# A change to a kernel

A Trainium2 kernel in raw Bass. Each change is traced through the code before it is run; then its result is given, and at the end why.

## The inputs

The reference program's inputs, by name, type and shape:

~~~text
x: float32 [16, 256, 256]
cond_256: float32 [16, 64]
cond_64: float32 [16, 64]
mask_SxS_bk1: bool [256, 256]
L0_cond_input_basis: float32 [64, 256]
L0_cond_mode_to_rank: float32 [64, 64]
L0_cond_output_basis: float32 [64, 256]
L1_cond_Wq: float32 [256, 256]
L1_cond_Wk: float32 [256, 256]
L1_cond_Wv: float32 [256, 256]
L1_cond_Wo: float32 [256, 256]
L1_cond_g1w: float32 [256, 64]
L1_cond_g1b: float32 [256]
L1_cond_b1w: float32 [256, 64]
L1_cond_b1b: float32 [256]
L1_cond_g2w: float32 [256, 64]
L1_cond_g2b: float32 [256]
L1_cond_b2w: float32 [256, 64]
L1_cond_b2b: float32 [256]
L1_cond_gate_w: float32 [1024, 256]
L1_cond_hid_w: float32 [1024, 256]
L1_cond_out_w: float32 [256, 1024]
L2_cond_Wqkv: float32 [768, 256]
L2_cond_bqkv: float32 [768]
L2_cond_Wout: float32 [256, 256]
L2_cond_bout: float32 [256]
L2_cond_Wc1: float32 [256, 320]
L2_cond_bc1: float32 [256]
L2_cond_Wc2: float32 [16, 256]
L2_cond_bc2: float32 [16]
L2_cond_We1: float32 [256, 64]
L2_cond_be1: float32 [256]
L2_cond_We2: float32 [256, 256]
L2_cond_be2: float32 [256]
L2_cond_ln_g: float32 [256]
L2_cond_ln_b: float32 [256]
L3_cond_Wq: float32 [256, 256]
L3_cond_Wk: float32 [256, 256]
L3_cond_Wv: float32 [256, 256]
L3_cond_Wo: float32 [256, 256]
L3_cond_rms_scale: float32 [256]
L3_cond_Wc: float32 [512, 64]
L3_cond_bc: float32 [512]
~~~

## The kernel

This version passes the check below. Parts that the changes do not touch are left out, as marked.

~~~python
import math
from contextlib import ExitStack
import numpy as np
import concourse.bass as bass
from concourse import mybir
F32 = mybir.dt.float32
F32R = mybir.dt.float32r
BF16 = mybir.dt.bfloat16
ALU = mybir.AluOpType
ACT = mybir.ActivationFunctionType
AX = mybir.AxisListType.X
P = 128
NBATCH, S, D = 16, 256, 256
H, HD = 16, 16
TC, DC = S // P, D // P
C = 64
HC = C // 2
# ... lines 18 to 20 left out
HG = 4
NG = H // HG
HW = 32
QUADS = P // HW
TB = S // HW
# ... lines 26 to 48 stand in the diff
ONCE = {"ortho": -33.5, "top": -30.3, "shares": -26.5}
# ... lines 50 to 56 stand in the diff
class Event:
    def __init__(self, sem, per, base=0):
        self.sem, self.per, self.base = sem, per, base
    def at(self, b, k):
        return b * self.per + (k + self.base)
    def after(self, batches):
        return Event(self.sem, self.per, self.base + batches * self.per)
class Ring:
    def __init__(self, sem, banks):
        self.sem, self.banks, self.index, self.read = sem, banks, {}, []
    def add(self, use, event, b, k):
        self.index[use] = len(self.read)
        self.read.append((event, b, k))
    def bank(self, *use):
        return self.banks[self.index[use] % len(self.banks)]
    def wait_filled(self, eng, *use):
        eng.wait_ge(self.sem, self.index[use] + 1)
        return self.bank(*use)
    def wait_free(self, pe, *use):
        u = self.index[use] - len(self.banks)
        if u >= 0:
            event, b, k = self.read[u]
# ... lines 79 to 88 stand in the diff
            out += [(slot + i / 1000, what, 2 * u + i) for u, slot in enumerate(at) for i in range(2)]
        elif isinstance(at, tuple):
            out += [(slot, what, k) for k, slot in enumerate(at)]
# ... lines 92 to 103 left out
def probs_buffers():
    ring, place, before, last = list(range(PBUF)), {}, {}, {}
# ... lines 106 to 114 left out
def cond_resid_kernel(nc, ins, out):
    with ExitStack() as ctx:
        def sb(name, shape, dt=F32):
            return ctx.enter_context(nc.sbuf_tensor(name, shape, dt))
        def sem(name):
            return ctx.enter_context(nc.semaphore(name))
        banks = [ctx.enter_context(nc.psum_tensor(f"bank{i}", [P, 512], F32)) for i in range(8)]
        pv_bank, acc_bank = banks[6], banks[7]
        n_probs = PBUF * TC * S
        work = sb("work", [P, n_probs + 4 * S + HMBUF * S])
        probs = work[:, 0:n_probs + MORE * TC * S].rearrange("p (h t s) -> p h t s", h=PBUF + MORE, t=TC)
        place, before = probs_buffers()
# ... lines 127 to 138 left out
        setup, ffn, setup_late = Carver(work), Carver(work), Carver(yt[:, :, :].rearrange("p c s -> p (c s)"))
        ffn.at = n_probs
        ot_raw = sb("ot_raw", [P, NG, S])
        setup_more = Carver(ot_raw[:, :, :].rearrange("p g s -> p (g s)"))
        ident = sb("ident", [P, P])
        ident_bf = sb("ident_bf", [P, P], BF16)
        below = setup([HC, HC])
        ones = sb("ones", [P, P])
        raw, raw_t, raw_t2 = setup([C, C]), setup([HC, C]), setup([HC, C])
        cond_a = sb("cond_a", [CA, NBATCH])
        cond_w = setup([CA, 10, P])
        we1 = setup([CA, D])
# ... lines 151 to 163 left out
        w_c2 = sb("w_c2", [P, DC, H])
        bqk = sb("bqk", [P, 4])
        bv_rows, bout_rows = sb("bv_rows", [P, D]), sb("bout_rows", [P, D])
        bc2_rows = sb("bc2_rows", [P, H])
        w_mod = setup([CA, 2 * D])
        rms_rows = setup_late([P, D])
        mask_q, mask_k = (setup([P, TC * S // 4]).bitcast(mybir.dt.uint8).rearrange("p (t s) -> p t s", t=TC) for _ in range(2))
        big_q, big_k = sb("big_q", [P, TC, S], BF16), sb("big_k", [P, TC, S], BF16)
        w_c2q = sb("w_c2q", [P, DC, QUADS, HW])
        bc2_q, bc2_col = sb("bc2_q", [P, HW]), sb("bc2_col", [P, HW])
        field = sb("field", [P, TB, HW])
        some_key = sb("some_key", [P, TC])
        half = sb("half", [P, TC])
# ... lines 177 to 184 stand in the diff
        h_rank = sb("h_rank", [P, S])
# ... lines 186 to 193 stand in the diff
        ot = sb("ot", [P, DC, S])
# ... lines 195 to 197 left out
        yn = sb("yn", [P, TC, D])
        th, act1 = ffn([P, 2, S]), ffn([P, 2, S])
        hm = ffn([P, HMBUF, S])
        masked = c1t[:, :, :].bitcast(BF16).rearrange("p a (t s) -> p a t s", t=TC)
        tick = sb("tick", [1, 2])
        ez = c1t[:, 0, :]
        turned_o = ot_raw[:, :, :].rearrange("p (u c) (j w) -> p u c j w", u=DC, w=HW)
# ... lines 205 to 217 left out
        vsum = xn[:, 0, :]
# ... lines 219 to 224 left out
        s_first, s_ld0, s_ld = sem("s_first"), sem("s_ld0"), {n: sem(f"s_ld{n}") for n in LAYERS}
        s_memset = sem("s_memset")
# ... lines 227 to 229 left out
        s_mtr, s_rank, s_tables, s_raw_field, s_var, s_rstd, s_fld, s_fld_t = (sem(f"s_{a}") for a in ("mtr", "rank", "tables", "raw_field", "var", "rstd", "fld", "fld_t"))
# ... lines 231 to 234 left out
        def ev(name, per):
            return Event(sem(name), per)
        x_loaded, h_spec_ok, h_rank_ok, x1_ok = ev("x_loaded", 16), ev("h_spec_ok", 1), ev("h_rank_ok", 1), ev("x1_ok", 1)
        sq1, ms1, inv1, xn_ok = ev("sq1", TC), ev("ms1", 1), ev("inv1", 1), ev("xn_ok", TC)
        y_ok, sq2, ms2, inv2 = ev("y_ok", 1), ev("sq2", TC), ev("ms2", 1), ev("inv2", 1)
        yn_ok, yt_ok, xy_ok = ev("yn_ok", TC), ev("yt_ok", DC), ev("xy_ok", 1)
# ... lines 241 to 252 stand in the diff
                self.n, self.events = n, {}
                def shared(name, per):
                    known = before.events.get(name) if before else None
# ... lines 256 to 275 stand in the diff
                    return [(head, what, self.qk_lo, "qk".index(what) + 1)]
                reader = {"rank": (h_rank_ok, 1), "cond": (x1_ok, 1), "xT": (self.xt, DC),
                          "v": (v_raw if self.n == 2 else self.vp, 1), "coh1": (c1_ok, DC), "coh2": (ez_ok, 1), "sumv": (share_ok, 1), "yT": (yt_ok, DC)}
                return [(head, what, *reader[what])] if what in reader else []
        lay = {}
# ... lines 281 to 283 left out
        for n, what, k, b in schedule("tensor"):
            for ring, name, event, count in lay[n].banks_of(what, k):
                ring.add((n, b, name), event, b, count)
        def run_layers(engine, steps_of):
# ... lines 288 to 293 stand in the diff
        loads0 = [(raw_t, "raw_t"), (raw_t2, "raw_t2"), (cond_a, "cond_a"),
                  (cond_w, "cond_w"), (we1, "we1"), (we2, "we2"), (be2, "be2"), (ln_gb, "ln_gb"), (pe_t, "pe_t"),
                  (w_basis[:, :, 0:C], "w_basis"), (w_outb[0:C, :], "w_outb"), (mask_q, "mask_q"), (mask_k, "mask_k"),
                  (bqk, "bqk"), (w_mod, "w_mod"), (rms_rows, "rms")]
        loads1 = [(wqkvo1, "wqkvo1"), (w_gate, "w_gate"), (w_hid, "w_hid"), (w_down, "w_down"),
                  (w_c1, "w_c1"), (w_c2, "w_c2"), (bv_rows, "bv"), (bout_rows, "bout"), (bc2_rows, "bc2")]
        def start_layers(eng):
            eng.wait_ge(s_ld0, 16 * (len(loads0) + 2))
            eng.wait_ge(s_ld[1], 16 * len(loads1))
        mark = {}
        block = ctx.enter_context(nc.Block())
        @block.vector
        def _(dve):
# ... lines 307 to 311 left out
            def eliminate(name):
                for j in range(HC - 1):
                    part = slice(j, HC + j + 1)
# ... lines 315 to 346 left out
            def once(what):
                if what == "ortho":
# ... lines 349 to 352 left out
                    link(dve.tensor_tensor(sgn[:], mtr[0:C, 0:C], raw[:], ALU.mult))
                    mark["Q"] = count[0]
                    dve.wait_ge(s_sign, 1)
                    link(dve.tensor_scalar(twice[:], banks[4][0:C, 0:1], 0.0, 2.0, ALU.is_ge, ALU.mult))
                    dve.wait_ge(s_ld0, 16 * (len(loads0) + 2))
                    dve.scalar_tensor_tensor(cvec[0:C, RANK, :], cvec[0:C, RANK, :], twice[:], cvec[0:C, RANK, :], ALU.mult, ALU.subtract)\
                        .then_inc(s_rank, 1)
                if what == "top":
                    dve.wait_ge(s_fs, 1)
                    link(dve.tensor_reduce(fs[:, 4:5], banks[6][0:NBATCH, 0:S], AX, ALU.max))
                    dve.tensor_scalar(fs[:, 5:6], fs[:, 4:5], -1.0, None, ALU.mult).then_inc(s_top, 1)
# ... lines 364 to 379 left out
            def steps_of(n):
                L = lay[n]
                def step(what, k, b, par):
# ... lines 383 to 393 left out
                    if what in ("q", "k"):
                        side = "qk".index(what)
# ... lines 396 to 402 left out
                        else:
                            part = slice(DC * side, DC * (side + 1))
                            a = dve.tensor_tensor(qk_lo[:, part, :], bank[:, :].rearrange("p (c s) -> p c s", c=DC), qk_hi[:, part, :], ALU.subtract)
                        a.then_inc(L.qk_lo.sem, 1)
                    if what == "coh3":
# ... lines 408 to 427 stand in the diff
                        dve.scalar_tensor_tensor(lo, top, -1.0, hi, ALU.mult, ALU.subtract).then_inc(L.negs.sem, 1)
                        dve.wait_ge(L.negs.sem, L.negs.at(b, 2 * k + 2))
# ... lines 430 to 436 stand in the diff
                        dve.transpose(ot_raw[:, DC * u:DC * (u + 1), :].rearrange("p c s -> p (c s)"), pv_bank[:, :]).then_inc(L.o_raw.sem, 1)
                    if what == "rz":
                        dve.wait_ge(L.o_raw.sem, L.o_raw.at(b, k + 1))
# ... lines 440 to 446 stand in the diff
                        dve.reciprocal(rz[:, k, :, :], total).then_inc(L.rz.sem, 1)
                    if what == "norm":
# ... lines 449 to 465 stand in the diff
                        dve.tensor_tensor(y[:], acc_bank[:, :].rearrange("p (t d) -> p t d", t=TC), xres[:, b, :, :], ALU.add).then_inc(y_ok.sem, 1)
                    if what == "yn":
# ... lines 468 to 504 left out
        def _(sp):
            for tile, name in loads_first:
                sp.dma_start(tile[:], ins[name]).then_inc(s_first, 16)
            for tile, name in loads0:
                src = ins[name]
                if len(src.shape) == 1:
                    src = rows(name, P)
                sp.dma_start(tile[:], src).then_inc(s_ld0, 16)
            sp.wait_ge(s_memset, 5)
            sp.dma_start(cvec[0:C, SPEC, :], ins["cond_a"][0:C, :]).then_inc(s_ld0, 16)
            sp.dma_start(cvec[0:C, RANK, :], ins["cond_64t"]).then_inc(s_ld0, 16)
            for g in range(NBATCH // 4):
                sp.dma_start(xres[:, 4 * g:4 * (g + 1), :, :], ins["x_t"][4 * g:4 * (g + 1)].rearrange("b p c s -> p b c s")).then_inc(s_xt[g], 16)
            for tile, name in loads1:
# ... lines 519 to 521 left out
                sp.dma_start(tile[:], src).then_inc(s_ld[1], 16)
            def steps_of(n):
# ... lines 524 to 530 stand in the diff
                        sp.dma_start(w_out[2], ins["wqkvo2"][:, 3]).then_inc(s_ld[3], 16)
                        sp.dma_start(wqkvo3, ins["wqkvo3"]).then_inc(s_ld[3], 16)
                    if what == "load" and n == 1:
                        sp.wait_ge(x1_ok.sem, x1_ok.at(b, 0))
                        sp.wait_ge(s_memset, 1)
                        sp.dma_start(x_in[:], ins["x"][b].rearrange("(t p) d -> p t d", p=P)).then_inc(x_loaded.sem, 16)
                    if what == "stack" and n == 1 and b == 0 and k == 0:
# ... lines 538 to 549 stand in the diff
                        sp.wait_ge(L.qk_lo.sem, L.qk_lo.at(b, side + 1))
# ... lines 551 to 557 stand in the diff
                return step
            run_layers("sync", steps_of)
            sp.wait_ge(stored.sem, 16 * NBATCH)
        @block.gpsimd
        def _(pool):
# ... lines 563 to 572 stand in the diff
                    if k:
                        pool.wait_ge(s_memset, k)
                    pool.memset(*clears[k]).then_inc(s_memset, 1)
# ... lines 576 to 595 stand in the diff
            pool.tensor_tensor(fs[:, 3:4], fs[:, 2:3], half[0:NBATCH, 0:1], ALU.pow).then_inc(s_rstd, 1)
# ... lines 597 to 605 left out
            pool.tensor_tensor(mod_rest[:, D:2 * D], mod_rest[:, D:2 * D], rms_rows[:], ALU.mult).then_inc(s_mod_scaled, 1)
            pool.wait_ge(s_mod_scaled, 1)
            pool.tensor_tensor(mod_rest[:, D:2 * D], mod_rest[:, D:2 * D], rms_rows[:], ALU.add).then_inc(s_mod_scaled, 1)
            pool.wait_ge(s_mod_scaled, 2)
# ... lines 610 to 616 stand in the diff
            pool.wait_ge(s_mod_rest, 2)
            root("C")
            pool.wait_ge(s_root, 2)
            def steps_of(n):
                L = lay[n]
                def step(what, k, b, par):
# ... lines 623 to 641 left out
                    if what == "vsum":
# ... lines 643 to 648 left out
                        pool.tensor_tensor(vsum.rearrange("p (h d) -> p h d", h=H), vp[par][:, 0, :, 0:HD], vp[par][:, 1, :, 0:HD], ALU.add).then_inc(vsum_ok.sem, 1)
                    if what == "field":
                        if b == 0:
# ... lines 652 to 666 stand in the diff
                        rsqrt(b, statb, sq3, ms3, inv3, some_key)
# ... lines 668 to 690 left out
                pool.wait_ge(s_coh, DC + 3 + w)
            run_layers("gpsimd", steps_of)
        @block.scalar
        def _(act):
            act.wait_ge(s_ld0, 16 * (len(loads0) + 2))
            act.activation(th_c[:], cond_a[0:C, :], ACT.Tanh, scale=0.5).then_inc(s_tanh, 1)
            act.activation(less[:], cond_a[0:C, :], ACT.Copy, scale=-1.0).then_inc(s_tanh, 1)
            act.wait_ge(s_memset, 5)
            act.wait_ge(s_tanh, 2)
            act.activation(th_c[:], th_c[:], ACT.Identity, scale=-0.5, bias=half[0:C, 0:1]).then_inc(s_tanh, 1)
            act.wait_ge(s_cond, 1)
            act.copy(cvec[:, 0:10, :], banks[4][:, 0:10 * NBATCH].rearrange("p (v b) -> p v b", v=10)).then_inc(s_cvec, 1)
            act.activation(a1[:], banks[5][:, 0:DC * NBATCH].rearrange("p (c b) -> p c b", c=DC), ACT.Relu).then_inc(s_cvec, 1)
            act.copy(ident_bf[:], ident[:]).then_inc(s_tables, 1)
            act.activation(big_q[:], mask_q[:], ACT.Copy, scale=BIG).then_inc(s_tables, 1)
            act.activation(big_k[:], mask_k[:], ACT.Copy, scale=BIG).then_inc(s_tables, 1)
            for t in range(TC):
                act.activation(keys_left[:, t, :], mask_q[:, t, :], ACT.Identity, scale=-1.0, bias=ones[:, 0:1],
                               accum_out=some_key[:, t:t + 1]).then_inc(s_keys, 1)
            act.wait_ge(s_raw_field, 1)
            act.activation(fld[0:NBATCH, 0, :], banks[6][0:NBATCH, 0:D], ACT.Copy, accum_out=fs[:, 0:1]).then_inc(s_mean, 1)
# ... lines 712 to 729 left out
            for half_row in range(2):
                part = slice(D * half_row, D * (half_row + 1))
# ... lines 732 to 748 left out
            def steps_of(n):
                L = lay[n]
                def step(what, k, b, par):
# ... lines 752 to 773 left out
                    if what in ("q", "k"):
                        side = "qk".index(what)
# ... lines 776 to 785 left out
                    if what == "v":
                        bank = head.wait_filled(act, n, b, "v")
                        done = v_raw if n == 2 else L.vp
# ... lines 789 to 795 left out
                    if what == "coh2":
# ... lines 797 to 799 left out
                        act.activation(ez, bank[:, 0:S], ACT.Exp, scale=-1.0, bias=bc2_q[:, 0:1]).then_inc(ez_ok.sem, 1)
                    if what == "sumv":
                        bank = head.wait_filled(act, n, b, "sumv")
# ... lines 803 to 816 stand in the diff
                            act.wait_ge(L.x_new.sem, L.x_new.at(b, 0))
                        else:
                            act.wait_ge(lay[1].x_new.sem, lay[1].x_new.at(NBATCH, 0))
# ... lines 820 to 841 left out
        def _(pe):
            pe.wait_ge(s_first, 16 * len(loads_first))
            pe.matmul(banks[7][0:HC, 0:C], raw[:, 0:HC], raw[:], start=True, stop=True)
            pe.matmul(banks[7][0:HC, C:C + HC], raw[:, HC:C], raw[:, HC:C], start=True, stop=True).then_inc(s_gram, 1)
            pe.wait_ge(s_ld0, 16 * (len(loads0) + 2))
            for v in range(10):
                pe.matmul(banks[4][:, v * NBATCH:(v + 1) * NBATCH], cond_w[:, v, :], cond_a[:], start=True, stop=True)
            for c in range(DC):
                m = pe.matmul(banks[5][:, c * NBATCH:(c + 1) * NBATCH], we1[:, c * P:(c + 1) * P], cond_a[:], start=True, stop=True)
            m.then_inc(s_cond, 1)
            pe.wait_ge(s_memset, 2)
# ... lines 853 to 896 left out
            def steps_of(n):
                L = lay[n]
# ... lines 899 to 916 left out
                def step(what, k, b, par):
# ... lines 918 to 953 left out
                    if what == "coh2":
# ... lines 955 to 958 left out
                        for i in range(DC):
# ... lines 960 to 993 stand in the diff
                        bank = head.wait_free(pe, n, b, "sumv")
                        for quad in range(QUADS):
# ... lines 996 to 1054 left out
    one = np.ones((1, 1), np.float32)
# ... lines 1056 to 1085 left out
def kernel(**inputs):
# ... lines 1087 to 1089 left out
    arrays, ins = {}, {}
    for name, a in layouts({k: np.asarray(a) for k, a in inputs.items()}).items():
        a = np.ascontiguousarray(a)
        arrays[f"in_{name}"] = a
        ins[name] = nc.dram_tensor(f"in_{name}", a.shape, mybir.dt.from_np(a.dtype), kind="ExternalInput").ap()
# ... lines 1095 to 1098 left out
~~~

## The check

Each version is built for the chip and then run in the instruction-level simulator with its race detector on. The run must end, and the outputs must be finite and agree with the reference within bounds. A version can fail by a data race, a semaphore race, a deadlock, NaN or inf, wrong values, a read of memory that it has not written, or a refusal by the build. The simulator fills memory that was never written with NaN and refuses most reads of bytes that still belong to an earlier tile.

## Change 1, to the kernel above

~~~diff
--- before.py
+++ after.py
@@ -26,23 +26,25 @@
 PBUF = 8
 MORE = 4
 HALF = H // 2
+PAIRS, UNIT = H // 2, H // 4
+QKBUF = 3
 HMBUF = 4
 LAYERS = (1, 2, 3)
-SMALL_CLEARS, CLEARS = 10, 24
+SMALL_CLEARS, CLEARS = 10, 20
 SLOTS = H
 SLOT = {
     1: {
         "smax": -13.9, "pv": (8.3, 16.3), "rz": (8.80, 16.60), "norm": (9.30, 16.90), "neg": (-6.41, 1.59), "max": (-6.11, 3.88), "xT": -25.61, "q": -24.35,
         "stack": (-25.3, -22.08, -15.9, -16.88), "k": -22.83, "v": -12.2, "load": -46, "rank": -33,
-        "cond": -31.47, "squares": -30.67, "xn": -28.51, "oT": 17.5, "wo": 20.5, "yn": 23.31, "yT": 25.44,
+        "cond": -31.47, "squares": -30.67, "xn": -28.51, "oT": (11.50, 17.50), "wo": 20.5, "yn": 23.31, "yT": 25.44,
         "ffn": (25.73, 1.15), "down": (26.94, 1.15)},
     2: {
         "smax": -14.7, "pv": (9.43, 17.26), "rz": (9.93, 17.56), "norm": (10.43, 17.86), "neg": (-6.46, 1.15), "max": (-5.77, 2.71), "xT": -26.2, "q": -24.49,
         "stack": (-23.72, -22.05, -15.9, -14.62), "k": -23.91, "v": -11.32, "load": -30, "coh1": -11.96,
-        "coh2": -10.62, "coh3": -10.31, "vsum": 1.0, "sumv": 4.0, "field": 5.0, "oT": 18.0, "wo": 19.6},
+        "coh2": -10.62, "coh3": -10.31, "vsum": 1.0, "sumv": 4.0, "field": 5.0, "oT": (12.00, 18.00), "wo": 19.6},
     3: {
         "smax": -14.18, "pv": (9.2, 15.39), "rz": (9.70, 15.69), "norm": (10.20, 15.99), "neg": (-6.23, 1.31), "max": (-6.13, 2.38), "xT": -26.55, "q": -25.22,
-        "stack": (-25.1, -20.12, -15.9, -15.8), "k": -23.68, "v": -11.38, "mod": 13.22, "oT": 17.0, "wo": 18.6,
+        "stack": (-25.1, -20.12, -15.9, -15.8), "k": -23.68, "v": -11.38, "mod": 13.22, "oT": (11.00, 17.00), "wo": 18.6,
         "squares": 23.07, "resid": 24.6},
 }
 LATER = {"vector": {"q": -0.2, "k": 0.5, "ffn": 0.3, "oT": 0.39, "field": -0.34, "pv": -0.22, "coh2": -0.06, "squares": 0.41}, "scalar": {"wo": 1.0, "pv": 0.2, "yn": -0.02, "oT": -0.25, "xn": -0.04, "ffn": -0.24, "xT": -0.33}, "gpsimd": {"max": -0.28, "oT": -0.2, "q": -0.42}}
@@ -50,7 +52,8 @@
 FI = 0.3 * 0.7
 COH_SHIFT, COH_BASE = math.log(1e-8 / (1.0 - FI)), (1.0 + 1e-8) / (1.0 - FI)
 BIG = -1e30
-SHIFT = 96
+ODD = 64
+SHIFT = 48
 SCORE_ROWS, SHIFTED_ROWS = SHIFT, SHIFT + 2
 G1, B1, G2, B2, C1, SPEC, RANK, SILU = 0, 2, 4, 6, 8, 10, 11, 12
 NV = 13
@@ -79,10 +82,10 @@
             pe.wait_ge(event.sem, event.at(b, k))
         return self.bank(*use)
 def plan(layer):
-    out = [(h, "probs", h) for h in range(H)]
+    out = [(2 * k, "probs", k) for k in range(PAIRS)]
     for what, at in SLOT[layer].items():
         if what == "smax":
-            out += [(at + h, what, h) for h in range(H)]
+            out += [(at + 2 * k, what, k) for k in range(PAIRS)]
         elif what in ("ffn", "down"):
             out += [(at[0] + at[1] * f, what, f) for f in range(FC)]
         elif what == "pv":
@@ -177,8 +180,8 @@
         guard = sb("guard", [P, TC])
         xres = sb("xres", [P, NBATCH, TC, D])
         cvec = sb("cvec", [P, NV, NBATCH])
-        qs = [sb(f"qs{i}", [P, H, S], F32R) for i in range(2)]
-        ks = [sb(f"ks{i}", [P, H, S], F32R) for i in range(2)]
+        qs = [sb(f"qs{i}", [P, PAIRS, S], F32R) for i in range(QKBUF)]
+        ks = [sb(f"ks{i}", [P, PAIRS, S], F32R) for i in range(QKBUF)]
         vp = [sb(f"vp{i}", [P, TC, H, HW]) for i in range(2)]
         coh = [sb(f"coh{i}", [P, TB, HW]) for i in range(2)]
         x_in, c1t = sb("x_in", [P, TC, D]), sb("c1t", [P, DC, S])
@@ -186,8 +189,8 @@
         xn = sb("xn", [P, TC, D])
         xt = sb("xt", [P, DC, S])
         qk_hi, qk_lo = sb("qk_hi", [P, 4, S], F32R), sb("qk_lo", [P, 4, S], F32R)
-        rowmax = sb("rowmax", [P, TC, H])
-        negs = [sb(f"negs{u}", [P, 2, HALF, TC], F32R) for u in range(DC)]
+        rowmax = sb("rowmax", [P, DC, DC, UNIT, TC])
+        negs = [sb(f"negs{u}", [P, DC, 2, UNIT, TC], F32R) for u in range(DC)]
         nm = [sb(f"nm{u}", [2 * HALF * TC, P], F32R) for u in range(DC)]
         rz = sb("rz", [P, DC, DC, TB])
         on = sb("on", [P, DC, TB, DC, HD])
@@ -241,12 +244,11 @@
         th_ok, act1_ok, hm_ok = ev("th_ok", FC), ev("act1_ok", FC), ev("hm_ok", FC)
         c1_ok, ez_ok, coh_ok = ev("c1_ok", DC), ev("ez_ok", 1), ev("coh_ok", 1)
         vsum_ok = ev("vsum_ok", 1)
-        rz_coh, on_field, attn2_ok = ev("rz_coh", DC), ev("on_field", 1), ev("attn2_ok", 1)
+        rz_coh, on_field, attn2_ok = ev("rz_coh", DC), ev("on_field", DC), ev("attn2_ok", 1)
         share_ok, field_ok, v_raw, bias_ok = ev("share_ok", 1), ev("field_ok", 1), ev("v_raw", 1), ev("bias_ok", 1)
         sq3, ms3, inv3 = ev("sq3", TC), ev("ms3", 2), ev("inv3", 1)
         mod_full, down_part = ev("mod_full", 1), ev("down_part", FC)
-        head = Ring(sem("head_full"), banks[0:2])
-        middle = back = Ring(sem("scores_full"), banks[2:6])
+        head = middle = back = Ring(sem("banks_full"), banks[0:6])
         mod_ok, mod_sum, stored = ev("mod_ok", 1), ev("mod_sum", 3), ev("stored", 16)
         class Layer:
             def __init__(self, n, before):
@@ -256,20 +258,20 @@
                     self.events[name] = known.after(NBATCH) if known else ev(name, per)
                     return self.events[name]
                 self.xt = shared("xt", DC)
-                self.vp = shared("vp", 1)
+                self.vp = ev(f"vp{n}", 1)
                 self.qk_hi, self.qk_lo = shared("qk_hi", 2), shared("qk_lo", 2)
                 self.stacked = [shared(f"stacked{u}", 16 * 6) for u in range(DC)]
                 self.rowmax, self.negs, self.nm = shared("rowmax", H), shared("negs", 2 * DC), shared("nm", DC * QUADS)
-                self.shifted = [shared(f"shifted{u}", 16) for u in range(DC)]
+                self.shifted = [shared(f"shifted{u}", 16 * DC) for u in range(DC)]
                 self.probs, self.pv, self.o_raw = shared("probs", H), shared("pv", NG), shared("o_raw", 2)
                 self.wo = shared("wo", 1)
                 self.rz, self.on, self.ot = shared("rz", DC), shared("on", DC), shared("ot", DC)
                 self.x_new = ev(f"x_new{n}", 1)
             def banks_of(self, what, k):
                 if what == "smax":
-                    return [(middle, f"s{k}", self.rowmax, k + 1)]
+                    return [(middle, f"s{k}{u}", self.rowmax, DC * k + u + 1) for u in range(DC)]
                 if what == "probs":
-                    return [(back, f"p{k}", self.probs, k + 1)]
+                    return [(back, f"p{k}{u}", self.probs, DC * k + u + 1) for u in range(DC)]
                 if what == "ffn":
                     return [(head, f"ffn{k}", hm_ok, k + 1)]
                 if what in ("q", "k"):
@@ -288,6 +290,9 @@
             steps = {n: steps_of(n) for n in LAYERS}
             for n, what, k, b in schedule(engine):
                 steps[n](what, k, b, b % 2)
+        def stacks(n, b):
+            i = ((n - 1) * NBATCH + b) % QKBUF
+            return qs[i], ks[i]
         def rows(name, n):
             return ins[name].rearrange("(a d) -> a d", a=1).to_broadcast([n, ins[name].shape[0]])
         loads_first = [(raw, "raw"), (ident, "ident"), (below, "below")]
@@ -408,20 +413,22 @@
                         dve.wait_ge(ez_ok.sem, ez_ok.at(b, 1))
                         dve.transpose(coh[par][:, :, :].rearrange("p j w -> p (j w)"), ez).then_inc(coh_ok.sem, 1)
                     if what == "smax":
-                        if n == 3:
-                            dve.wait_ge(L.rowmax.sem, L.rowmax.at(b, max(k - 1, 0)))
-                        bank = middle.wait_filled(dve, n, b, f"s{k}")
-                        if n == 3:
-                            dve.memset(tick[:, k % 2:k % 2 + 1], 0.0)
-                            for t in range(TC):
-                                a = dve.tensor_tensor_reduce(masked[:, k % 2, t, :], bank[:, t * S:(t + 1) * S], big_q[:, t, :], 1.0, 2 * BIG,
-                                                             ALU.add, ALU.max, rowmax[:, t, k:k + 1])
-                        else:
-                            a = dve.tensor_reduce(rowmax[:, :, k:k + 1], bank[:, :].rearrange("p (t s) -> p t s", t=TC), AX, ALU.max)
-                        a.then_inc(L.rowmax.sem, 1)
+                        for u in range(DC):
+                            i, top = DC * k + u, rowmax[:, k // UNIT, u, k % UNIT, :]
+                            if n == 3:
+                                dve.wait_ge(L.rowmax.sem, L.rowmax.at(b, max(i - 1, 0)))
+                            bank = middle.wait_filled(dve, n, b, f"s{k}{u}")
+                            if n == 3:
+                                dve.memset(tick[:, u:u + 1], 0.0)
+                                for t in range(TC):
+                                    a = dve.tensor_tensor_reduce(masked[:, u, t, :], bank[:, t * S:(t + 1) * S], big_q[:, t, :], 1.0, 2 * BIG,
+                                                                 ALU.add, ALU.max, top[:, t:t + 1])
+                            else:
+                                a = dve.tensor_reduce(top, bank[:, :].rearrange("p (t s) -> p t s", t=TC), AX, ALU.max)
+                            a.then_inc(L.rowmax.sem, 1)
                     if what == "neg":
-                        top = rowmax[:, :, HALF * k:HALF * (k + 1)].rearrange("p t h -> p h t")
-                        hi, lo = negs[k][:, 0, :, :], negs[k][:, 1, :, :]
+                        top = rowmax[:, k, :, :, :].rearrange("p u h t -> p u (h t)")
+                        hi, lo = (negs[k][:, :, part, :, :].rearrange("p u h t -> p u (h t)") for part in range(2))
                         dve.wait_ge(L.rowmax.sem, L.rowmax.at(b, HALF * (k + 1)))
                         dve.tensor_scalar(hi, top, -1.0, None, ALU.mult).then_inc(L.negs.sem, 1)
                         dve.wait_ge(L.negs.sem, L.negs.at(b, 2 * k + 1))
@@ -430,7 +437,7 @@
                         dve.wait_ge(L.shifted[k].sem, L.shifted[k].at(b, 0))
                         for w in range(QUADS):
                             part = slice(HW * w, HW * (w + 1))
-                            dve.transpose(nm[k][:, part].bitcast(F32), negs[k][part].rearrange("p a h t -> p (a h t)").bitcast(F32)).then_inc(L.nm.sem, 1)
+                            dve.transpose(nm[k][:, part].bitcast(F32), negs[k][part].rearrange("p u a h t -> p (u a h t)").bitcast(F32)).then_inc(L.nm.sem, 1)
                     if what == "pv" and k % 2 == 1:
                         u = k // 2
                         dve.wait_ge(L.pv.sem, L.pv.at(b, k + 1))
@@ -440,7 +447,7 @@
                         total = turned_o[:, k, :, :, HD]
                         if n == 2:
                             dve.wait_ge(coh_ok.sem, coh_ok.at(b, 1))
-                            dve.scalar_tensor_tensor(rz[:, k, :, :], coh[par][:, :, 0:QUADS].rearrange("p j (c a) -> p a c j", a=DC)[:, k, :, :],
+                            dve.scalar_tensor_tensor(rz[:, k, :, :], coh[par][:, :, DC * k:DC * (k + 1)].rearrange("p j a -> p a j"),
                                                      COH_BASE, total, ALU.add, ALU.mult).then_inc(rz_coh.sem, 1)
                             dve.wait_ge(rz_coh.sem, rz_coh.at(b, k + 1))
                             total = rz[:, k, :, :]
@@ -449,17 +456,16 @@
                         dve.wait_ge(L.rz.sem, L.rz.at(b, k + 1))
                         if n == 2:
                             dve.wait_ge(on_field.sem, on_field.at(b, 0))
-                        dve.tensor_tensor(on[:, :, :, k, :].rearrange("p c j d -> p (c j) d"), turned_o[:, k, :, :, 0:HD].rearrange("p c j d -> p (c j) d"),
-                                          rz[:, k, :, :].rearrange("p c (j a) -> p (c j) a", a=1).to_broadcast([P, DC * TB, HD]), ALU.mult)\
+                        dve.tensor_tensor(on[:, k, :, :, :].rearrange("p j u d -> p u j d"), turned_o[:, k, :, :, 0:HD],
+                                          rz[:, k, :, :].rearrange("p u (j a) -> p u j a", a=1).to_broadcast([P, DC, TB, HD]), ALU.mult)\
                             .then_inc(L.on.sem, 1)
                     if what == "oT":
                         if n == 2:
-                            dve.wait_ge(on_field.sem, on_field.at(b, 1))
+                            dve.wait_ge(on_field.sem, on_field.at(b, k + 1))
                         else:
-                            dve.wait_ge(L.on.sem, L.on.at(b, DC))
+                            dve.wait_ge(L.on.sem, L.on.at(b, k + 1))
                         dve.wait_ge(L.wo.sem, L.wo.at(b, 0))
-                        for c in range(DC):
-                            dve.transpose(ot[:, c, :], on[:, c, :, :, :].rearrange("p j u d -> p (j u d)")).then_inc(L.ot.sem, 1)
+                        dve.transpose(ot[:, k, :], on[:, k, :, :, :].rearrange("p j u d -> p (j u d)")).then_inc(L.ot.sem, 1)
                     if what == "wo" and n == 1:
                         dve.wait_ge(L.wo.sem, L.wo.at(b, 1))
                         dve.wait_ge(xy_ok.sem, xy_ok.at(b, 0))
@@ -524,7 +530,7 @@
                 L = lay[n]
                 def step(what, k, b, par):
                     if what == "load" and n == 2 and b == 0:
-                        sp.wait_ge(L.vp.sem, L.vp.at(0, 0))
+                        sp.wait_ge(lay[1].vp.sem, lay[1].vp.at(NBATCH, 0))
                         sp.dma_start(wqkvo1[:, 0:3], ins["wqkvo2"][:, 0:3]).then_inc(s_ld[2], 16)
                     if what == "wo" and n == 2 and b == 0:
                         sp.wait_ge(hm_ok.sem, hm_ok.at(NBATCH, 0))
@@ -538,12 +544,13 @@
                         sp.wait_ge(s_memset, CLEARS)
                     if what == "stack":
                         u, side = k // 2, k % 2
-                        dst, first = (qs, ks)[side][par][:, HALF * u:HALF * (u + 1), :], DC * side + u
+                        dst, first = stacks(n, b)[side], DC * side + u
                         done = L.stacked[u]
                         def stack(part, row):
-                            sp.dma_start(dst[HD * row:HD * (row + 1)].bitcast(F32), part[:, first, :].bitcast(F32)).then_inc(done.sem, 16)
-                        if not (n == 1 and b < 2):
-                            sp.wait_ge(L.probs.sem, L.probs.at(b - 2, HALF * (u + 1)))
+                            at = ODD * u + HD * row
+                            sp.dma_start(dst[at:at + HD, :, :].bitcast(F32), part[:, first, :].bitcast(F32)).then_inc(done.sem, 16)
+                        if not (n == 1 and b < QKBUF):
+                            sp.wait_ge(L.probs.sem, L.probs.at(b - QKBUF, H))
                         sp.wait_ge(L.qk_hi.sem, L.qk_hi.at(b, side + 1))
                         stack(qk_hi, 0)
                         stack(qk_hi, (2, 1)[side])
@@ -551,7 +558,9 @@
                         stack(qk_lo, (1, 2)[side])
                     if what == "max":
                         sp.wait_ge(L.nm.sem, L.nm.at(b, QUADS * (k + 1)))
-                        sp.dma_start(qs[par][SHIFT:SHIFT + 2, HALF * k:HALF * (k + 1), :].bitcast(F32), nm[k][:].bitcast(F32)).then_inc(L.shifted[k].sem, 16)
+                        for u in range(DC):
+                            at, part = ODD * u + SHIFT, slice(HALF * DC * u, HALF * DC * (u + 1))
+                            sp.dma_start(stacks(n, b)[0][at:at + 2, UNIT * k:UNIT * (k + 1), :].bitcast(F32), nm[k][part, :].bitcast(F32)).then_inc(L.shifted[k].sem, 16)
                     if what == "resid":
                         sp.wait_ge(L3.x_new.sem, L3.x_new.at(b, 1))
                         sp.dma_start(out[b].rearrange("(t p) d -> p t d", p=P), xres[:, b, :, :]).then_inc(stored.sem, 16)
@@ -563,10 +572,10 @@
             clears = [(half[:], -0.5), (ones[:], 1.0), (guard[:], 1e-6), (cvec[:], 0.0), (cvec[C:CA, SILU, :], 1.0),
                       (w_basis[:, :, C:P], 0.0), (w_outb[C:P, :], 0.0), (mtr[:], 0.0), (silu3[:], 0.0), (eps[:], 1e-5)]
             assert len(clears) == SMALL_CLEARS
+            for i in range(QKBUF):
+                clears += [(ks[i][rows_1:rows_1 + HW, :, :].bitcast(F32), 1.0) for rows_1 in (HW, ODD + HW)]
             for i in range(2):
-                clears += [(qs[i][32:64, :, :].bitcast(F32), 0.0), (qs[i][64:96, :, :].bitcast(F32), 0.0),
-                           (ks[i][32:64, :, :].bitcast(F32), 0.0), (ks[i][64:96, :, :].bitcast(F32), 0.0),
-                           (ks[i][96:98, :, :].bitcast(F32), 1.0), (vp[i][:, :, :, HD:HW], 0.0), (vp[i][:, :, :, HD:HD + 1], 1.0)]
+                clears += [(vp[i][:, :, :, HD:HW], 0.0), (vp[i][:, :, :, HD:HD + 1], 1.0)]
             assert len(clears) == CLEARS
             def clear(first, end):
                 for k in range(first, end):
@@ -576,20 +585,20 @@
             def root(name):
                 pool.wait_ge(s_vch, mark[name])
                 pool.tensor_tensor(gj_c[:, 3:4], gj_c[:, 2:3], half[0:HC, 0:1], ALU.pow).then_inc(s_root, 1)
-            clear(0, 15)
-            pool.wait_ge(s_memset, 15)
+            clear(0, 13)
+            pool.wait_ge(s_memset, 13)
             pool.wait_ge(s_tanh, 3)
             pool.tensor_tensor(cvec[0:C, SILU, :], th_c[:], less[:], ALU.mult).then_inc(s_silu, 1)
             pool.wait_ge(s_silu, 1)
-            clear(15, 18)
-            pool.wait_ge(s_memset, 18)
+            clear(13, 15)
+            pool.wait_ge(s_memset, 15)
             pool.wait_ge(s_first, 16 * len(loads_first))
             for g in range(P // HC):
                 column = HC * g % (P - HC)
                 pool.tensor_copy(pick[HC * g:HC * (g + 1), :], ident[HC * g:HC * (g + 1), column:column + NBATCH]).then_inc(s_pick, 1)
                 pool.wait_ge(s_pick, g + 1)
-            clear(18, 19)
-            pool.wait_ge(s_memset, 19)
+            clear(15, 16)
+            pool.wait_ge(s_memset, 16)
             pool.wait_ge(s_var, 1)
             pool.tensor_tensor(fs[:, 2:3], fs[:, 1:2], eps[:], ALU.add).then_inc(s_var, 1)
             pool.wait_ge(s_var, 2)
@@ -610,7 +619,7 @@
             pool.wait_ge(s_mod_part, 1)
             pool.tensor_tensor(mod_rest[:], mod_rest[:], mod_parts[:], ALU.subtract).then_inc(s_mod_rest, 1)
             pool.wait_ge(s_mod_rest, 1)
-            clear(19, CLEARS)
+            clear(16, CLEARS)
             pool.wait_ge(s_memset, CLEARS)
             pool.wait_ge(s_mod_part, 3)
             pool.tensor_tensor(mod_rest[2 * HC:3 * HC, :], mod_rest[2 * HC:3 * HC, :], mod_parts[2 * HC:3 * HC, :], ALU.subtract).then_inc(s_mod_rest, 1)
@@ -652,15 +661,17 @@
                             pool.wait_ge(s_field, QUADS)
                             pool.wait_ge(x1_ok.sem, x1_ok.at(NBATCH, 0))
                         pool.wait_ge(share_ok.sem, share_ok.at(b, 1))
+                        if b:
+                            pool.wait_ge(on_field.sem, on_field.at(b, 0))
                         for c in range(DC):
                             a = pool.tensor_tensor(field_v[:, c, :, :], share_v[:, c, :].rearrange("p (a w) -> p a w", a=1).to_broadcast([P, TB, HW]),
                                                    field[:, :, b:b + 1].to_broadcast([P, TB, HW]), ALU.mult)
                         a.then_inc(field_ok.sem, 1)
-                    if what == "norm" and n == 2 and k == DC - 1:
+                    if what == "norm" and n == 2:
                         pool.wait_ge(field_ok.sem, field_ok.at(b, 1))
-                        pool.wait_ge(L.on.sem, L.on.at(b, DC))
-                        flat = on[:, :, :, :, :].rearrange("p c j u d -> p (c j u d)")
-                        pool.tensor_tensor(flat, flat, x_in[:, :, :].rearrange("p t d -> p (t d)"), ALU.add).then_inc(on_field.sem, 1)
+                        pool.wait_ge(L.on.sem, L.on.at(b, k + 1))
+                        flat = on[:, k, :, :, :].rearrange("p j u d -> p (j u d)")
+                        pool.tensor_tensor(flat, flat, x_in[:, k, :], ALU.add).then_inc(on_field.sem, 1)
                     if what == "squares" and n == 3:
                         if b == 0:
                             pool.wait_ge(s_some, 1)
@@ -803,14 +814,16 @@
                         act.wait_ge(field_ok.sem, field_ok.at(b, 0))
                         act.copy(share_v, bank[:, 0:DC * HW].rearrange("p (c w) -> p c w", c=DC)).then_inc(share_ok.sem, 1)
                     if what == "probs":
-                        bank = back.wait_filled(act, n, b, f"p{k}")
-                        if before[n, b, k]:
-                            n_was, b_was, k_was = before[n, b, k]
-                            act.wait_ge(lay[n_was].pv.sem, lay[n_was].pv.at(b_was, k_was // HG + 1))
-                        elif n == 2:
-                            act.wait_ge(down_part.sem, down_part.at(NBATCH, 0))
-                        act.activation(probs[:, place[n, b, k], :, :], bank[:, :].rearrange("p (c s) -> p c s", c=TC), ACT.Exp, scale=HD ** -0.5)\
-                            .then_inc(L.probs.sem, 1)
+                        for u in range(DC):
+                            i = DC * k + u
+                            bank = back.wait_filled(act, n, b, f"p{k}{u}")
+                            if before[n, b, i]:
+                                n_was, b_was, i_was = before[n, b, i]
+                                act.wait_ge(lay[n_was].pv.sem, lay[n_was].pv.at(b_was, DC * (i_was // HALF) + i_was % DC + 1))
+                            elif n == 2:
+                                act.wait_ge(down_part.sem, down_part.at(NBATCH, 0))
+                            act.activation(probs[:, place[n, b, i], :, :], bank[:, :].rearrange("p (c s) -> p c s", c=TC), ACT.Exp, scale=HD ** -0.5)\
+                                .then_inc(L.probs.sem, 1)
                     if what == "wo" and n == 2:
                         act.wait_ge(L.wo.sem, L.wo.at(b, 1))
                         if b:
@@ -960,34 +973,46 @@
                             m = pe.matmul(bank[:, 0:S], w_c2q[:, i, :, :].rearrange("p q w -> p (q w)"), c1t[:, i, :], start=(i == 0), stop=(i == DC - 1))
                         m.then_inc(head.sem, 1)
                     if what == "smax":
-                        if k % HALF == 0:
-                            pe.wait_ge(L.stacked[k // HALF].sem, L.stacked[k // HALF].at(b, 16 * 6))
-                        bank = middle.wait_free(pe, n, b, f"s{k}")
+                        if k == 0:
+                            for u in range(DC):
+                                pe.wait_ge(L.stacked[u].sem, L.stacked[u].at(b, 16 * 6))
+                        q_rows, k_rows = stacks(n, b)
+                        pair = [middle.wait_free(pe, n, b, f"s{k}{u}") for u in range(DC)]
                         for t in range(TC):
-                            m = pe.matmul(bank[:, t * S:(t + 1) * S], qs[par][0:SCORE_ROWS, k, t * P:(t + 1) * P], ks[par][0:SCORE_ROWS, k, :],
-                                          start=True, stop=True)
-                        m.then_inc(middle.sem, 1)
+                            for u, bank in enumerate(pair):
+                                part = slice(ODD * u, ODD * u + SCORE_ROWS)
+                                m = pe.matmul(bank[:, t * S:(t + 1) * S], q_rows[part, k, t * P:(t + 1) * P], k_rows[part, k, :], start=True, stop=True)
+                                if t == TC - 1:
+                                    m.then_inc(middle.sem, 1)
                     if what == "probs":
-                        if k % HALF == 0:
-                            pe.wait_ge(L.shifted[k // HALF].sem, L.shifted[k // HALF].at(b, 16))
-                        bank = back.wait_free(pe, n, b, f"p{k}")
+                        if k % UNIT == 0:
+                            pe.wait_ge(L.shifted[k // UNIT].sem, L.shifted[k // UNIT].at(b, 16 * DC))
+                        q_rows, k_rows = stacks(n, b)
+                        pair = [back.wait_free(pe, n, b, f"p{k}{u}") for u in range(DC)]
                         if n == 3:
-                            pe.matmul(bank[:, :], ident_bf[:], big_k[:, :, :].rearrange("p c s -> p (c s)"), start=True, stop=False)
+                            for i in range(DC):
+                                for u, bank in enumerate(pair):
+                                    part = slice(ODD * ((u + i) % DC), ODD * ((u + i) % DC + 1))
+                                    pe.matmul(bank[:, :], ident_bf[part, :], big_k[part, :, :].rearrange("p c s -> p (c s)"), start=(i == 0), stop=False)
                         for c in range(TC):
-                            m = pe.matmul(bank[:, c * S:(c + 1) * S], ks[par][0:SHIFTED_ROWS, k, c * P:(c + 1) * P], qs[par][0:SHIFTED_ROWS, k, :],
-                                          start=(n != 3), stop=(n != 3 or c == TC - 1))
-                        m.then_inc(back.sem, 1)
+                            for u, bank in enumerate(pair):
+                                part = slice(ODD * u, ODD * u + SHIFTED_ROWS)
+                                m = pe.matmul(bank[:, c * S:(c + 1) * S], k_rows[part, k, c * P:(c + 1) * P], q_rows[part, k, :],
+                                              start=(n != 3), stop=(n != 3 or c == TC - 1))
+                                if c == TC - 1:
+                                    m.then_inc(back.sem, 1)
                     if what == "pv":
                         if k == 0:
                             pe.wait_ge(L.vp.sem, L.vp.at(b, 1))
                         if k % 2 == 0 and not (n == 1 and b == 0 and k == 0):
                             pe.wait_ge(L.o_raw.sem, L.o_raw.at(b, k // 2))
-                        pe.wait_ge(L.probs.sem, L.probs.at(b, HG * (k + 1)))
+                        v, u = k // DC, k % DC
+                        pe.wait_ge(L.probs.sem, L.probs.at(b, HALF * (v + 1)))
                         for c in range(TC):
                             for i in range(HG):
-                                j = HG * k + i
-                                m = pe.matmul(pv_bank[HW * i:HW * (i + 1), (k % 2) * S:(k % 2 + 1) * S], vp[par][:, c, DC * (j % HALF) + j // HALF, :],
-                                              probs[:, place[n, b, j], c, :], start=(c == 0), stop=(c == TC - 1))
+                                pair = UNIT * v + i
+                                m = pe.matmul(pv_bank[HW * i:HW * (i + 1), u * S:(u + 1) * S], vp[par][:, c, DC * pair + u, :],
+                                              probs[:, place[n, b, DC * pair + u], c, :], start=(c == 0), stop=(c == TC - 1))
                         m.then_inc(L.pv.sem, 1)
                     if what == "sumv":
                         pe.wait_ge(vsum_ok.sem, vsum_ok.at(b, 1))
~~~

### Trace

1. Hunks in order.
 - Constants: PAIRS=8, UNIT=4, QKBUF=3, CLEARS 20, SHIFT 48, ODD 64. `oT` becomes a two-step tuple; `plan` emits 8 pair steps for `probs` and `smax`.
 - `qs`/`ks` become 3 buffers of [128, 8, 256]; `rowmax` and `negs` are reshaped.
 - `on_field` counts DC per batch; one Ring covers banks 0-5; `vp{n}` is one semaphore per layer; `shifted` counts 32 per batch.
 - DVE smax, neg, nm, rz, norm and oT are re-indexed.
 - SP: the weight-load wait, the stack rows and the shift DMAs change.
 - Pool: clears are renumbered, `field` gains a wait, and the `norm` add runs per half.
 - ACT and PE: probs, smax and pv work on head pairs, the smax and probs matmuls on PE in row halves 0 and 64.

2. Clears. SMALL_CLEARS is 10, the `ks` loop adds 3*2=6 and the `vp` loop adds 2*2=4, which makes 20 and agrees with CLEARS. Pool runs 0-13, 13-15, 15-16, 16-20 without a gap. The printed waits for values 1, 2 and 5 fall among the first ten clears, which keep their order.

3. Rows read by the matmuls. For u=0 the stack DMAs write rows 0-15, 16-31 and 32-47; for u=1 they write 64-111. smax reads `slice(ODD*u, ODD*u+48)`, so every row is written. probs reads 50 rows: q rows 48-49 and 112-113 come from the shift DMA, and k rows 48-49 and 112-113 hold 1.0 from clears over 32:64 and 96:128. Those clears also touch k rows 32-47. Could a late clear overwrite stacked data? `sp.wait_ge(s_memset, CLEARS)` stands at the first stack on SP (slot -25.3, the earliest of the four), so all 20 clears are done.

4. Buffer reuse. Index ((n-1)*16+b)%3. Layer 1: b=0,1,2 use 0,1,2 without a wait, and b=3 waits `probs.at(0,16)`. At layer 2, b=0 the index is 16%3=1; `at(-3,16)` on the shared event gives 256-48+16=224, the end of layer 1 batch 13, and 13%3=1. Batch 15 of layer 3 has index 47%3=2 and waits for batch 12, index 44%3=2. ACT's probs increment follows the reading matmuls, so no old read remains.

5. Stack counts. Three DMAs per side and two sides give 96 = 16*6 per u. Could batch b+1's increments meet batch b's wait? That depends on the writers of `qk_hi`/`qk_lo` waiting for `stacked`; those lines are left out, and those source buffers are single as before.

6. Shift path. `negs[k]` holds (u a h t) = 2*2*4*2 = 32 values, so each 32x32 transpose fills nm rows 0-31. Rows 16u..16u+15 are (a h t) x 128 columns = 2048 elements, equal to destination [2, 4, 256]. Both DMAs add 16 to one semaphore; PE waits for 32, and `nm` for b+1 waits `shifted.at(b+1,0)`, so the next pair cannot be in flight early.

7. rowmax. Pair k writes `[k//4, u, k%4, :]`, two increments per pair; neg k=0 waits for 8, after pairs 0-3. For n==3, i alternates `masked[:, u]`; the wait for i-1 completions covers step i-2, which used the same half. The next batch's write follows neg's wait for 2k+2 on the same engine, so neg's reads are over.

8. Ring. `ring.add` appends s{k}0, s{k}1. PE fills them in alternation and increments at the last t, u=0 then u=1, so counts follow the list. The Trainium skill's tensor engine page says matmuls start and complete in program order, so concurrency of the row groups does not swap the two increments. Reader counts DC*k+u+1 match the DVE and ACT increments.

9. Early banks. Head steps now take banks 2-5 earlier: rank bank 0, cond 1, xT 2, q 3, k 4. Does k at -22.83 overwrite `banks[4]` that DVE reads for `twice`? That read precedes the `s_rank` increment; the rank matmul's waits and other setup uses are left out, so this remains the least visible part.

10. Two row tiles and one bank. In smax and probs, row half u writes only bank u of the pair. In layer 3 the mask goes rows 0->A, rows 64->B, rows 64->A, rows 0->B, then scores rows 0->A, rows 64->B. Are two row tiles in one bank at once? The Trainium skill's PSUM page says different row tiles must not do that. The third matmul uses the row half of the second, so it queues behind it; the second starts no earlier than the first, and both stream 512 columns, so the first has ended. The fourth queues behind the first and starts after the third, by when the second has ended. The score matmul into A queues behind the fourth; the one into B starts after it. The alternation separates them, though no semaphore does.

11. Mask arithmetic. `ident_bf[part, :]` with K=64 writes all 128 output partitions. i=0 starts the bank over 512 columns and i=1 adds, so the sum is the whole identity product. Scores follow with start=False.

12. Head mapping. pv k=2v+u uses vp column 2(4v+i)+u and probs head 2*pair+u, in quadrant i. The old mapping put real head 8c+2i+k at coh column 2c+k; now it is 8v+2i+u at 2v+u, the slice `DC*k:DC*(k+1)`. `on[:, v, j, u, d]` keeps the old layout. norm's operands have partition plus three free dims, [2, 8, 16], which agrees with three 3-D patterns.

13. probs reuse. Head i is read by pv step 2*(i//8)+i%2, and ACT waits one more than that. In layer 1, head 8 at slot 8 may wait for pv 0 at 8.3; pv 0 needs only heads 0-7, and PE reaches it while two banks wait to be read. No cycle shows. `place` must hold 16 heads per batch; its filling lines are left out.

14. Field. Pool adds half k after `L.on.at(b,k+1)`; oT k waits `on_field.at(b,k+1)`; norm waits `at(b,0)`, both halves of the earlier batch. `field` waits for the same before overwriting x_in. oT increments `ot` once per step, two in all.

15. vp. Own semaphores give pv `at(b,1)` from 1 upward. The weight load formerly used the shared base; it now waits for 16 on layer 1's semaphore, the same moment. SBUF for the stacks falls from 64 to 48 KiB.

16. Weighing. No printed line fails. The riskiest new access is layer 3's accumulation across two row halves into one bank, closed by the `(u + i) % DC` alternation with in-order matmuls. Unseen setup bank reads and `probs_buffers` keep some doubt. A pass is expected.

Verdict before the run: it passes the check (chance of passing: 66 in 100).

### Result

The version failed with a data race.

~~~text
PsumBankConflict: PSUM bank conflict (core 0): PE WRITE(bank1) and the earlier PE WRITE(bank1) both use PSUM bank 1, partitions 0-31, and nothing orders them: the earlier instruction is PE instruction #4855 and engine PE is only synchronized with PE instructions through #4846. PSUM collision: two Tensor Engine matmuls from different row tiles (stationary operands at SBUF partitions 0 and 64, tiling mode 64x128) write the same PSUM bank quadrant (partitions 0-127 and 0-127) without ordering. The PE array runs different row tiles of one tiling mode concurrently; on trn2 this is NRT error 1004 (PSUM_COLLISION) at 4 or more fp32 columns per matmul and silently wrong sums at 1-2 columns.
Prior Instruction I-19319 :  PE Matmult wait:S[rowmax]>=526 out=[dt.float32@bank1_set:[[512, 128], [1, 512]]] in=[dt.bfloat16@big_k_set:[[512, 64], [1, 512]], dt.bfloat16@ident_bf_set:[[128, 64], [1, 128]]] start_tensor_calc=True stop_tensor_calc=False tile_size=(64, 128) tile_position=(0, 0) 
Current Instruction I-19321 :  PE Matmult out=[dt.float32@bank1_set:[[512, 128], [1, 512]]] in=[dt.bfloat16@big_k_set+32768:[[512, 64], [1, 512]], dt.bfloat16@ident_bf_set+8192:[[128, 64], [1, 128]]] start_tensor_calc=False stop_tensor_calc=False tile_size=(64, 128) tile_position=(64, 0) 
~~~

## Trying a fix

The message names two PE writes to bank1 with no ordering between them: I-19319 reads ident_bf and big_k at tile_position (0, 0), and I-19321 reads them at (64, 0). Both are layer 3 mask matmuls. With `i` = 0 and `u` = 0, `part` is rows 0-63; with `i` = 1 and `u` = 0 it is rows 64-127, into the same bank. The `(u + i) % DC` line set this off: its alternation supplies queue order only, and row tiles of one mode run concurrently. The second bank of the pair gets the same two row tiles. A repair must give each bank its mask from one row tile, and the identity product needs all 128 rows. One full-height matmul per bank supplies that, while the smax and score matmuls keep their row halves.

~~~diff
--- before.py
+++ after.py
@@ -991,8 +991,6 @@
                         pair = [back.wait_free(pe, n, b, f"p{k}{u}") for u in range(DC)]
                         if n == 3:
-                            for i in range(DC):
-                                for u, bank in enumerate(pair):
-                                    part = slice(ODD * ((u + i) % DC), ODD * ((u + i) % DC + 1))
-                                    pe.matmul(bank[:, :], ident_bf[part, :], big_k[part, :, :].rearrange("p c s -> p (c s)"), start=(i == 0), stop=False)
+                            for bank in pair:
+                                pe.matmul(bank[:, :], ident_bf[:], big_k[:, :, :].rearrange("p c s -> p (c s)"), start=True, stop=False)
                         for c in range(TC):
                             for u, bank in enumerate(pair):
~~~

In a layer 3 `probs` step each bank of the pair now gets one 128-row mask matmul, then score matmuls from one row half only, so within the step no bank sees both tiles of the 64x128 mode. The sum is unchanged, and the start still covers all 512 columns before the scores add. The new risk is the step from a 128-row matmul to a 64-row one in the same bank without a semaphore; the message limits concurrency to one tiling mode. Faults later in layer 3 may still be hidden, but its counts look sound. Chance of passing: 88 in 100.

The patched version passed the check.

The run confirms that a full-height mask matmul followed by 50-row scores on 64-row tiles passes the check; the patched version was not run on a chip. The patch cures the fault. It gives up the change's split of the mask matmuls over two row halves, and their possible overlap; smax and the scores keep theirs. "A repair must give each bank its mask from one row tile" is too strong: a wait on completion could also order the two tiles.

## Why change 1 failed

The rule that decides the case is in the message and on the Trainium skill's PSUM page: different row tiles may not access one bank at the same time, and software must order them. No semaphore wait stands between the two mask matmuls.

Before the change, the mask matmul took all of `ident_bf[:]` and the scores started at row 0, so neither step put two row tiles of one tiling mode into a bank.

Overlapping writes would raise error 1004 on a chip. Whether this alternation overlaps there was not tried.

The trace in hindsight. Step 10 found the exact place and asked the right question, then closed it wrongly: "The alternation separates them, though no semaphore does." It derived an order from stream lengths and a shared row half, and took that timing for synchronization. The PSUM page it cited asks software to synchronize row tiles. The in-order start and completion cited in step 8 does not say that one matmul completes before a later one on another row tile starts.

Step 16 called the alternation the line that closes the risk; it was the fault, so its "No printed line fails" is false too. Step 10's remark that smax writes only bank u from row half u holds; its same claim for probs is contradicted by its own layer 3 list. The claim was already true of the scores; the patched version takes the mask out of the row halves.

To carry over. When a contraction is split into row halves that run as separate PE row tiles of one tiling mode, check that each PSUM bank quadrant receives matmuls from one of them only, or that a wait or an explicit drain orders them. Issue order and equal stream lengths do not supply that ordering.
